# A change to a kernel

A Trainium2 kernel in raw Bass for eight cores. Each change is traced through the code before it is run; then its result is given, and at the end why.

## The inputs

From the reference program:

~~~python
kernel_name = 'mk_xattn_ffn_d2_seqx_r8_2c94a7'
~~~

The reference program's inputs, by name, type and shape, before any split over the cores:

~~~text
x: float32 [32, 128, 128]
ctx_1024: float32 [32, 128, 128]
L0_xattn_Wq: float32 [128, 128]
L0_xattn_bq: float32 [128]
L0_xattn_Wk: float32 [128, 128]
L0_xattn_bk: float32 [128]
L0_xattn_Wv: float32 [128, 128]
L0_xattn_bv: float32 [128]
L0_xattn_Wo: float32 [128, 128]
L0_xattn_bo: float32 [128]
L0_ffn_clip_x: float32 [1]
L0_ffn_clip_down: float32 [1]
L0_ffn_w_gate: float32 [352, 128]
L0_ffn_w_up: float32 [352, 128]
L0_ffn_w_down: float32 [128, 352]
L1_xattn_Wq: float32 [128, 128]
L1_xattn_Wk: float32 [128, 128]
L1_xattn_Wv: float32 [128, 128]
L1_xattn_bv: float32 [128]
L1_xattn_Wo: float32 [128, 128]
L1_xattn_bo: float32 [128]
L1_ffn_gate_w: float32 [16, 128]
L1_ffn_expert_bias: float32 [16]
L1_ffn_w1: float32 [16, 128, 128]
L1_ffn_w2: float32 [16, 128, 128]
L1_ffn_w3: float32 [16, 128, 128]
L1_ffn_sw1: float32 [128, 128]
L1_ffn_sw2: float32 [128, 128]
L1_ffn_sw3: float32 [128, 128]
~~~

## The kernel

This version passes the check below. Parts that the changes do not touch are left out, as marked.

~~~python
from contextlib import ExitStack, contextmanager
import concourse.bass as bass
from concourse import mybir
F32 = mybir.dt.float32
F16 = mybir.dt.float16
BF16 = mybir.dt.bfloat16
ALU = mybir.AluOpType
ACT = mybir.ActivationFunctionType
AX = mybir.AxisListType
P = 128
B = 32
S = 128
D = 128
# ... lines 14 to 17 left out
CB = 4
CT = CB * S
NC = B // CB
CORES = 8
OWN = NC // CORES
OB = B // CORES
# ... lines 24 to 29 left out
R = HG * DK
MROW = 3 * R
# ... lines 32 to 36 left out
MSCALE = 1024.0
# ... lines 38 to 51 left out
def build(nc, x, ctxT, w, consts, outT):
    ds = bass.ds
    with ExitStack() as top:
# ... lines 55 to 58 left out
        X = sb("X", [P, B, D])
# ... lines 60 to 62 left out
        CMX = sb("CMX", [P, NC])
# ... lines 64 to 86 left out
        KPB = sb("KPB", [P, 2, NG, CT], F16)
        KP = [KPB[:, u] for u in range(2)]
# ... lines 89 to 99 left out
        def chunk_root(dve, moments, b, step):
            nc.vector.tensor_copy(MEAN[:, :], moments[:, b:b + CB, 0])
            nc.vector.tensor_scalar(VAR[:, :], moments[:, b:b + CB, 1], EPS, None, ALU.add).then_inc(step, 1)
            dve.wait_ge(step, 2)
            nc.vector.tensor_tensor(NWS[:, :], RSTD[:, :], RSTD[:, :], ALU.mult).then_inc(step, 1)
            dve.wait_ge(step, 3)
            nc.vector.scalar_tensor_tensor(NWS[:, :], NWS[:, :], -0.5, VAR[:, :], ALU.mult, ALU.mult).then_inc(step, 1)
            dve.wait_ge(step, 4)
            nc.vector.scalar_tensor_tensor(RSTD[:, :], NWS[:, :], 1.5, RSTD[:, :], ALU.add, ALU.mult).then_inc(step, 1)
            dve.wait_ge(step, 5)
        def own_power(pool, step):
            pool.wait_ge(step, 1)
            nc.gpsimd.tensor_tensor(RSTD[:, :], VAR[:, :], CONST[:, 1, :], ALU.pow).then_inc(step, 1)
        q_hi, q_lo, k_hi, k_lo = range(4)
        RING_V = 3
        V_SLOT1 = NC % RING_V
        def k_stores(scratch, u):
            rows = scratch.rearrange("(m n d) t -> m d n t", n=3, d=DK)
            return [(rows[:, :, n, :], HL[:, u, part, :]) for n, part in ((0, k_hi), (2, k_hi), (1, k_lo))]
        def q_stores(scratch, u):
            rows = scratch.rearrange("(m n d) t -> m d n t", n=3, d=DK)
            return [(rows[:, :, n, :], HL[:, u, part, :]) for n, part in ((0, q_hi), (1, q_hi), (2, q_lo))]
        def k_loads(scratch, u):
            return [(KP[u][0:MROW, :, :], scratch.rearrange("(g r) t -> r g t", g=NG))]
        def q_loads(scratch, u):
            rows = scratch.rearrange("(g h r) t -> h r g t", g=NG, h=HG)
            step = MROW // HG
# ... lines 127 to 134 stand in the diff
            first = L == 0
            nb = B if first else OB
            chunks = nb // CB
            TL = 3 if first else OB
            if first:
                PIECES = [(4 * c + p - (5 if c else 9), c, p) for c in range(chunks) for p in range(4)]
                PIECES += [(4 * chunks + p - 5, chunks, p) for p in (K_PIECE, V_PIECE)]
            else:
                PIECES = []
            order = {(c, p): n for n, (_, c, p) in enumerate(PIECES)}
            at_step = {}
            for step, c, p in PIECES:
                at_step.setdefault(0 if first and step == -1 else step, []).append((c, p))
            LOWS = [(c, p) for _, c, p in PIECES if p in (K_PIECE, Q_PIECE)]
            low_order = {cp: n for n, cp in enumerate(LOWS)}
            START = -12 if first else 0
# ... lines 151 to 158 stand in the diff
                return 2 * half if b < TL else 0
            def piece_bank(c, p):
                if first and (c, p) == (1, V_PIECE):
                    return bank[6]
                return bank[(0, 1, 6, 5)[p]] if first and c == 0 else bank[5]
            def q_slot(c):
                return c % 2
            def v_slot(c):
                return c % RING_V if first else V_SLOT1
            with ExitStack() as own:
                def osb(name, shape, dt=F32):
                    return own.enter_context(nc.sbuf_tensor(f"{name}{L}", shape, dt))
                XN = osb("XN", [P, 2, CB, D])
                XNT = osb("XNT", [P, 2, CT])
                PT = osb("PT", [P, 2, NG, HG * S])
                OT = osb("OT", [P, 2, 2 * S])
                M = osb("M", [P, 2, H])
                MT = osb("MT", [H, 2, S], F16)
                REC = osb("REC", [P, 2, H])
                OQ = osb("OQ", [P, 2, D])
                OF = osb("OF", [P, 2, S])
                if first:
                    CX = osb("CX", [P, 2, CT])
                    NWT = osb("NWT", [P, 2, 2, CB])
                    w_raw = osb("w_raw", [P, n_w])
                    w_in, w_split = sem("expert_weights_loaded"), sem("expert_weights_split")
                    cx_in = [sem(f"ctx_loaded{u}") for u in range(2)]
# ... lines 186 to 189 left out
                xn0, biased = sem(f"x_normed_{t}"), sem(f"x_biased_{t}")
                piece_mm, kept, low = (sem(f"{n}_{t}") for n in ("piece_mm", "piece_kept", "low_made"))
                stored_q = [sem(f"q_stored{u}_{t}") for u in range(2)]
                prob_in = [sem(f"probs_operands_loaded{u}_{t}") for u in range(2)]
                s_mm, maxed = sem(f"scores_ready_{t}"), sem(f"maxima_taken_{t}")
                m_turned, m_kept = sem(f"maxima_turned_{t}"), sem(f"maxima_kept_{t}")
                m_in = [sem(f"maxima_row_loaded{u}_{t}") for u in range(2)]
                st_mm, exped = sem(f"scores_T_ready_{t}"), sem(f"probs_ready_{t}")
                pv, ot_kept, turned = sem(f"pv_done_{t}"), sem(f"out_T_kept_{t}"), sem(f"out_turned_{t}")
                recd, normed = sem(f"denominators_inverted_{t}"), sem(f"out_normalised_{t}")
                of_turned, of_kept = sem(f"out_F_turned_{t}"), sem(f"out_F_kept_{t}")
                proj, added = sem(f"out_projected_{t}"), sem(f"residual_added_{t}")
                otz = sem(f"out_bank_zeroed_{t}")
                root = sem(f"own_root_{t}")
                NPROB = (1 if first else 0) + HG
                def wait(eng, semaphore, value):
                    if value > 0:
                        eng.wait_ge(semaphore, value)
                def alive(b):
                    return 0 <= b < nb
                def late(s):
                    return not first and s == nb
                with nc.Block() as block:
                    @block.sync
                    def _(sp):
                        def load_ctx(c):
                            if c >= 2:
# ... lines 217 to 222 stand in the diff
                            else:
                                sp.wait_ge(kept, 4)
                            for n, (dst, src) in enumerate(stores):
                                if n == len(stores) - 1:
                                    if first:
                                        sp.wait_ge(low, low_order[c, piece] + 1)
                                    else:
                                        sp.wait_ge(low, 2)
                                sp.dma_start(dst, src).then_inc(done, 16)
                        def store_k(c):
                            store(c, K_PIECE, k_stores(k_scratch[c % 2], q_slot(c)), stored_k[c % 2])
                        def store_q(c):
                            store(c, Q_PIECE, q_stores(q_scratch[c % 2], q_slot(c)), stored_q[c % 2])
                        def load_k(c):
                            u = q_slot(c)
                            sp.wait_ge(stored_k[u], 48 * (c // 2 + 1))
                            if c < 2:
                                sp.wait_ge(rows_set[c], 1)
                            else:
                                sp.wait_ge(st_mm, ((c - 1) * CB) * NG)
                            for dst, src in k_loads(k_scratch[u], u):
                                sp.dma_start(dst, src).then_inc(prob_in[u], 16)
                        def load_q(c):
                            u = q_slot(c)
                            sp.wait_ge(stored_q[u], 48 * (c // 2 + 1))
                            if first and c < 2:
                                sp.wait_ge(zeroed[c], 1)
                            elif first:
                                sp.wait_ge(st_mm, ((c - 1) * CB) * NG)
                            for dst, src in q_loads(q_scratch[u], u):
                                sp.dma_start(dst, src).then_inc(prob_in[u], 16)
                        def store_maxima(b):
                            u, tok = q_slot(b // CB), slice(b % CB * S, (b % CB + 1) * S)
                            sp.wait_ge(m_kept, b + 1)
# ... lines 257 to 267 stand in the diff
                                    load_ctx(c)
                                if first and s == (0 if c == 1 else 4 * c - 4):
                                    store_k(c)
                                if first and c < chunks:
                                    if s == 4 * c - 2:
                                        load_k(c)
                                    if s == 4 * c - 1:
                                        store_q(c)
                                    if s == 4 * c:
                                        load_q(c)
                            if not first and s == 0:
                                store_q(0)
# ... lines 280 to 285 stand in the diff
                        if first:
                            load_k(chunks)
                            u = q_slot(chunks)
                            sp.wait_ge(prob_in[u], 16 * (NPROB * (chunks // 2) + 1))
                    @block.gpsimd
                    def _(pool):
                        count = [0]
                        def link(ins):
                            count[0] += 1
                            ins.then_inc(pstep, 1)
                            pool.wait_ge(pstep, count[0])
                        def normalise(which, moments, aggregated, c, out, done):
                            b = slice(c * CB, (c + 1) * CB)
                            full = [P, CB, D]
                            var, mean = moments[:, b, 1], moments[:, b, 0]
                            v, r = NWT[:, which, 0, :], NWT[:, which, 1, :]
                            pool.wait_ge(aggregated, (c + 1) * CB)
                            link(nc.gpsimd.tensor_tensor(v, var, CONST[:, 0, :], ALU.add))
                            link(nc.gpsimd.tensor_tensor(r, v, CONST[:, 1, :], ALU.pow))
                            link(nc.gpsimd.tensor_tensor(v, v, r, ALU.mult))
                            link(nc.gpsimd.tensor_tensor(v, v, r, ALU.mult))
                            link(nc.gpsimd.tensor_tensor(v, v, CONST[:, 1, :], ALU.mult))
                            link(nc.gpsimd.tensor_tensor(v, v, CONST[:, 2, :], ALU.add))
                            link(nc.gpsimd.tensor_tensor(r, r, v, ALU.mult))
                            link(nc.gpsimd.tensor_tensor(out, X[:, b, :], mean.unsqueeze(2).to_broadcast(full), ALU.subtract))
                            nc.gpsimd.tensor_tensor(out, out, r.unsqueeze(2).to_broadcast(full), ALU.mult).then_inc(done, 1)
                        def normalise_in(c):
                            if c >= 2:
                                pool.wait_ge(piece_mm, order[c - 2, XT_PIECE] + 1)
                            pool.wait_ge(xn0, c)
                            normalise(0, MV0, agg0, c, XN[:, c % 2], xn0)
                        def normalise_out(c):
                            normalise(1, MV1, agg1, c, XOWN[:, :, :] if c == 0 else X[:, c * CB:(c + 1) * CB, :], xn1)
                        def add_bias(c):
                            if first and c == 0:
                                pool.wait_ge(biases_made, 1)
                            pool.wait_ge(xn0, c + 1 if first else OB)
                            xs = X[:, c * CB:(c + 1) * CB, :]
                            nc.gpsimd.tensor_tensor(xs, xs, BO[:, L, :].unsqueeze(1).to_broadcast([P, CB, D]),
                                                    ALU.add).then_inc(biased, 1)
                        def split_weights(n):
                            a, b = (("w1", "sw1"), ("w3", "sw3"), ("w2", "sw2"))[n]
                            hi, lo = (part[:, n * n_w:(n + 1) * n_w] for part in (w_hi, w_lo))
                            pool.wait_ge(w_in, 32 * (n + 1))
                            nc.gpsimd.tensor_copy(hi, w_raw[:, :]).then_inc(w_split, 1)
                            pool.wait_ge(w_split, 2 * n + 1)
                            nc.gpsimd.tensor_tensor(lo, w_raw[:, :], hi, ALU.subtract).then_inc(w_split, 1)
                        def load_weights(n):
                            a, b = (("w1", "sw1"), ("w3", "sw3"), ("w2", "sw2"))[n]
                            if n:
                                pool.wait_ge(w_split, 2 * n)
                            raw = w_raw[:, :].rearrange("p (e i) -> p e i", i=D)
                            pool.dma_start(raw[:, 0:E, :], w[a]).then_inc(w_in, 16)
                            pool.dma_start(raw[:, E, :], w[b]).then_inc(w_in, 16)
                        if first:
# ... lines 341 to 346 stand in the diff
                                        normalise_in(c)
                                    if s == 4 * c - 2:
                                        add_bias(c)
                                    if c < chunks - 1 and s == 4 * c + CB + TL + 3:
                                        normalise_out(c)
                                for n in range(3):
                                    if s == 4 + 8 * n:
                                        load_weights(n)
                                    if s == 7 + 8 * n:
                                        split_weights(n)
                            own_power(pool, last_root)
                        else:
                            own_power(pool, root)
                            add_bias(0)
                    @block.tensor
                    def _(pe):
                        def piece(c, p):
                            n = order[c, p]
                            u = q_slot(c)
                            out = piece_bank(c, p)
                            if not first or n >= 4 and (c, p) != (1, V_PIECE):
                                wait(pe, kept, n)
                                wait(pe, low, sum(order[cp] < n for cp in LOWS))
                            if first and (c, p) == (1, V_PIECE):
                                pe.wait_ge(kept, order[0, XT_PIECE] + 1)
                            if p == XT_PIECE:
                                for j in range(CB):
                                    pe.wait_ge(xn0, c + 1 if first else j + 1)
# ... lines 375 to 387 left out
                        def scores(b, half):
# ... lines 389 to 391 left out
                            if at < 4:
                                wait(pe, maxed, 2 * b + half - (1 if b < TL else 0))
# ... lines 394 to 408 left out
                        def scores_T(b, g):
                            c = b // CB
                            u, tok = q_slot(c), slice(b % CB * S, (b % CB + 1) * S)
                            if g == 0 and b == 0:
                                pe.wait_ge(maxed, 2 * TL if first else 2 * (nb - 1))
# ... lines 414 to 420 left out
                            nc.tensor.matmul(bank[2 + g % 2], KP[u][0:MROW + 1, g, tok], QD[u][0:MROW + 1, g, :, tok],
                                             start=first, stop=True).then_inc(st_mm, 1)
                        def turn_maxima(b):
                            pe.wait_ge(maxed, 2 * b + 2)
                            wait(pe, m_kept, b)
                            wait(pe, normed, b - TL)
# ... lines 427 to 445 left out
                        def turn_out(b):
                            pe.wait_ge(ot_kept, b + 1)
                            wait(pe, m_kept, min(b + TL + 1, nb))
# ... lines 449 to 453 left out
                        def turn_normed(b):
                            pe.wait_ge(normed, b + 1)
                            wait(pe, added, b)
                            if first and b == 0:
                                pe.wait_ge(biases_made, 1)
                            nc.tensor.transpose(bank[7][:, 0:S], OQ[:, b % 2, :], identf).then_inc(of_turned, 1)
                        def project_out(b):
                            pe.wait_ge(of_kept, b + 1)
                            nc.tensor.matmul(bank[7][:, S:S + D], OF[:, b % 2, :], WO[:, L, :],
                                             start=True, stop=True).then_inc(proj, 1)
                        def turn_biases():
                            pe.wait_ge(made, 1)
                            for l in range(2):
                                nc.tensor.matmul(bank[7][:, l * D:(l + 1) * D], BVW[:, l, :], WO[:, l, :], start=True, stop=False)
                                ins = nc.tensor.matmul(bank[7][:, l * D:(l + 1) * D], onesf[0:1, :], bor[:, l, :],
                                                       start=False, stop=True)
                            ins.then_inc(biases_mm, 1)
                        if first:
                            pe.wait_ge(const_made, 1)
                            warm(WARM_START)
                            pe.wait_ge(packed_in, 16 * len(packed_loads))
                        else:
                            warm(WARM_L1)
                            for n, half in enumerate(HALVES):
                                for j in (2 * n, 2 * n + 1):
                                    pe.wait_ge(xn0, j + 1)
                                    ins = nc.tensor.transpose(bank[5 + n][:, j % 2 * S:(j % 2 + 1) * S], XN[:, 0, j, :], identf)
                                ins.then_inc(piece_mm, 1)
                                warm(WARM_STEP)
                            for n, half in enumerate(HALVES):
                                pe.wait_ge(kept, n + 1)
                                nc.tensor.matmul(bank[4 + n][:, 0:CT // 2], WQ[:, 1, :], XNT[:, 0, half],
                                                 start=True, stop=True).then_inc(piece_mm, 1)
                        for s in range(START, LAST):
# ... lines 488 to 493 stand in the diff
                                warm(WARM_STEP)
                            if alive(t_):
                                scores_T(t_, 0)
                            if alive(o - 2):
                                project_out(o - 2)
                            if alive(t_):
                                scores_T(t_, 1)
                            if alive(s - 1) and not late(s):
                                turn_maxima(s - 1)
                            if alive(o):
                                product_v(o)
                            if alive(s):
                                scores(s, 1)
                            if alive(t_):
                                scores_T(t_, 2)
                            if first and 0 <= s < TL:
                                warm(WARM_FILL)
                            if late(s):
                                turn_maxima(s - 1)
                            for c, p in at_step.get(s, []):
                                piece(c, p)
                            if first and s == LAST - 1:
                                pe.wait_ge(maxed, 2 * nb)
# ... lines 517 to 523 stand in the diff
                            if alive(o - 1):
                                turn_normed(o - 1)
                            if alive(o):
                                turn_out(o)
                    @block.scalar
                    def _(act):
                        def keep_piece(c, p):
                            u = q_slot(c)
                            weights = 1 if not first or c == chunks else 0
                            act.wait_ge(piece_mm, order[c, p] + 1)
                            src = piece_bank(c, p)
                            if p == XT_PIECE:
                                ins = nc.scalar.copy(XNT[:, u, :], src)
                            if p in (K_PIECE, Q_PIECE):
                                part, bias = (k_hi, 1) if p == K_PIECE else (q_hi, 0)
                                if first and c >= 2:
                                    if p == K_PIECE:
                                        act.wait_ge(stored_k[u], 48 * (c // 2))
                                        act.wait_ge(spread, c - 1)
                                    else:
                                        act.wait_ge(stored_q[u], 48 * (c // 2))
                                        act.wait_ge(s_mm, 2 * (c - 1) * CB)
                                ins = nc.scalar.activation(HL[:, u, part, :], src, ACT.Identity,
                                                           bias=bqk[:, weights, bias:bias + 1])
                            if p == V_PIECE:
                                if first and c == 0:
                                    act.wait_ge(ones_set, 2)
                                if first and c >= RING_V:
# ... lines 552 to 558 left out
                            wait(act, pv, 2 * (b - 2) + g // 2 + 1)
                            nc.scalar.activation(PT[:, b % 2, g, :], bank[2 + g % 2], ACT.Exp, scale=SCALE).then_inc(exped, 1)
                        def keep_maxima(b):
                            act.wait_ge(m_turned, b + 1)
                            wait(act, m_in[b % 2], 16 * (b // 2))
                            nc.scalar.mul(MT[:, b % 2, :], bank[6][0:H, 0:S], -1.0 / MSCALE).then_inc(m_kept, 1)
                        def keep_out_T(b):
                            act.wait_ge(pv, 2 * b + 2)
                            wait(act, turned, b - 1)
                            nc.scalar.copy(OT[:, b % 2, :], bank[4][:, 0:2 * S]).then_inc(ot_kept, 1)
                        def keep_out_F(b):
                            act.wait_ge(of_turned, b + 1)
                            wait(act, proj, b - 1)
                            nc.scalar.copy(OF[:, b % 2, :], bank[7][:, 0:S]).then_inc(of_kept, 1)
                        if first:
                            for dst, src in packed_loads:
                                act.dma_start(dst, src).then_inc(packed_in, 16)
                            for dst, src in clip_loads:
                                act.dma_start(dst, src).then_inc(clips_in, 16)
                            act.wait_ge(const_made, 1)
                            nc.scalar.activation(SIG[:, 0:1], onesf[:, 0:1], ACT.Exp)
                        else:
                            for n, half in enumerate(HALVES):
                                act.wait_ge(piece_mm, n + 1)
                                nc.scalar.copy(XNT[:, 0, half], bank[5 + n][:, 0:CT // 2]).then_inc(kept, 1)
                            for n, half in enumerate(HALVES):
                                act.wait_ge(piece_mm, 2 + n + 1)
                                nc.scalar.activation(HL[:, 0, q_hi, half], bank[4 + n][:, 0:CT // 2], ACT.Identity,
# ... lines 587 to 593 stand in the diff
                                probs(t_, 0)
                                probs(t_, 1)
                            if alive(s - 1) and not late(s):
                                keep_maxima(s - 1)
                            if alive(o):
                                keep_out_T(o)
                            if alive(t_):
                                probs(t_, 2)
                            if late(s):
# ... lines 603 to 609 stand in the diff
                                nc.scalar.activation(SIG[:, :], clips[:, :], ACT.Exp, scale=-1.0).then_inc(expd, 1)
                            if alive(o - 1):
                                keep_out_F(o - 1)
                            if alive(t_):
                                probs(t_, 3)
                        if first:
                            ffn_weights_act(act)
                    @block.vector
                    def _(dve):
                        def stats_in(b):
                            if b % CB == 0:
                                dve.wait_ge(x_in[b // CB], 16)
                            nc.vector.bn_stats(STATS[:, 0, b, :], X[:, b, :]).then_inc(st0, 1)
                        def moments_in(b):
                            dve.wait_ge(st0, b + 1)
                            nc.vector.bn_aggr(MV0[:, b, :], STATS[:, 0, b, :]).then_inc(agg0, 1)
                        def make_low(c, p):
                            weights = 1 if not first or c == chunks else 0
                            u = q_slot(c)
                            part, bias = (k_hi, 1) if p == K_PIECE else (q_hi, 0)
                            dve.wait_ge(kept, order[c, p] + 1)
                            nc.vector.scalar_tensor_tensor(HL[:, u, part + 1, :], piece_bank(c, p), bqk[:, weights, bias:bias + 1],
                                                           HL[:, u, part, :], ALU.add, ALU.subtract).then_inc(low, 1)
                        def spread_k(c):
                            u = q_slot(c)
                            dve.wait_ge(kept, order[c, K_PIECE] + 1)
                            if c >= 2:
# ... lines 637 to 650 left out
                        def maxima(b, half):
# ... lines 652 to 655 left out
                            nc.vector.tensor_reduce(M[:, b % 2, 2 * HG * half:2 * HG * (half + 1)],
                                                    PS[:, at:at + 1024].rearrange("p (h t) -> p h t", t=S),
                                                    AX.X, ALU.max).then_inc(maxed, 1)
                        def residual(b):
# ... lines 660 to 662 left out
                            nc.vector.tensor_tensor(X[:, b, :], bank[7][:, S:S + D], X[:, b, :], ALU.add).then_inc(added, 1)
                        def stats_out(b):
                            dve.wait_ge(added, b + 1)
                            nc.vector.bn_stats(STATS[:, 1, b, :], X[:, b, :]).then_inc(st1, 1)
# ... lines 667 to 669 left out
                        def chunk_max(c):
                            dve.wait_ge(xn1, c + 1)
                            src = XOWN[:, :, :] if c == 0 else X[:, c * CB:(c + 1) * CB, :]
# ... lines 673 to 675 left out
                        def normalise_own():
                            chunk_root(dve, MV0, 0, root)
                            for b in range(OB):
                                ins = nc.vector.tensor_scalar(XN[:, 0, b, :], X[:, b, :], MEAN[:, b:b + 1],
                                                              RSTD[:, b:b + 1], ALU.subtract, ALU.mult)
                                if not first or b == OB - 1:
                                    ins.then_inc(xn0, 1)
# ... lines 683 to 690 left out
                        for s in range(START, LAST):
                            o = s - TL - 1
                            if first and s == START + OB:
                                prepare_biases(dve)
                            if s == (START + OB if first else nb):
                                wait(dve, maxed, 0 if first else 2 * nb)
                                nc.vector.memset(bank[4][:, 0:2 * S], 0.0).then_inc(otz, 1)
                            if alive(o - 1):
                                normalise(o - 1)
                            if alive(s):
                                maxima(s, 0)
                            if alive(o - 2):
                                residual(o - 2)
                            for b in stats_step.get(s, []):
                                stats_in(b)
                            if alive(o - 2):
                                stats_out(o - 2)
                            if alive(s):
                                maxima(s, 1)
                            for b in stats_step.get(s, []):
                                moments_in(b)
                                if b == OB - 1:
                                    dve.wait_ge(agg0, OB)
                                    normalise_own()
                            if alive(o - 2):
                                moments_out(o - 2)
                            for c in range(chunks + 1 if first else 0):
                                if s == (4 * c - 4 if c > 1 else (-8, TL)[c]):
                                    spread_k(c)
                            for c, p in at_step.get(s, []):
                                if (c, p) in low_order:
                                    make_low(c, p)
                            if first:
# ... lines 724 to 736 stand in the diff
                            chunk_root(dve, MV1, c * CB, last_root)
                            dve.wait_ge(xn1, chunks - 1)
                            for b in range(c * CB, nb):
                                ins = nc.vector.tensor_scalar(X[:, b, :], X[:, b, :], MEAN[:, b - c * CB:b - c * CB + 1],
                                                              RSTD[:, b - c * CB:b - c * CB + 1], ALU.subtract, ALU.mult)
                            ins.then_inc(xn1, 1)
                            chunk_max(c)
        SIG = sb("SIG", [P, 2])
        SW = sb("SW", [P, 2 * NI + 1])
        SWX = sb("SWX", [P, 2 * NI])
        SACT = sb("SACT", [P, 2])
        INV = sb("INV", [P, 2])
        AMX = sb("AMX", [P, 2, 2])
        WGT = sb("WGT", [P, 2, INNER], BF16)
        WDT = sb("WDT", [P, NI, D], BF16)
        SDB = sb("SDB", [P, D])
        WR = sb("WR", [P, 2 * NI, D])
        WDR = sb("WDR", [P, INNER])
        clips = sb("clips", [P, 2])
        ISW = sb("ISW", [P, 2 * NI + 1])
        sd_diag = sb("sd_diag", [P, D])
        packed_in, ffn_in, clips_in = (sem(f"{n}_loaded") for n in ("packed", "ffn_weights", "clips"))
        x_in = [sem(f"x_loaded{n}") for n in range(NC)]
        zeroed = [sem(f"operands_zeroed{u}") for u in range(2)]
        rows_set = [sem(f"maxima_scale_set{u}") for u in range(2)]
        ones_set, padded, made = sem("ones_set"), sem("short_tiles_padded"), sem("bias_operands_made")
        const_made = sem("constants_made")
        biases_mm, biases_made = sem("biases_mm"), sem("biases_made")
# ... lines 765 to 772 left out
        for k, name in enumerate(("w_gate", "w_up")):
            ffn_loads.append((WR[:, NI * k:NI * k + whole, :],
                              w[name][0:P * whole, :].rearrange("(i p) d -> p i d", p=P)))
            ffn_loads.append((WR[0:ROWS[-1], NI * k + whole, :], w[name][P * whole:INNER, :]))
        ffn_loads += later_loads
        def prepare_vector(dve):
            nc.vector.memset(CONST[:, 0, :], EPS)
            nc.vector.memset(CONST[:, 1, :], -0.5)
            nc.vector.memset(CONST[:, 2, :], 1.5)
            nc.vector.memset(onesf[:, :], 1.0).then_inc(const_made, 1)
            nc.vector.memset(WR[ROWS[-1]:P, NI - 1:2 * NI:NI, :], 0.0).then_inc(padded, 1)
        def prepare_biases(dve):
            dve.wait_ge(packed_in, 16 * len(packed_loads))
            for L in range(2):
                ins = nc.vector.tensor_scalar(BVW[:, L, :], identf, 0.0, bvc[:, L:L + 1], ALU.mult, ALU.add)
            ins.then_inc(made, 1)
        def warm(matmuls):
            for _ in range(matmuls):
                nc.tensor.matmul(bank[7][:, 3 * P:4 * P], onesf[:, :], onesf[:, :], start=True, stop=True)
        def prepare_biases(dve):
            dve.wait_ge(packed_in, 16 * len(packed_loads))
            for L in range(2):
                ins = nc.vector.tensor_scalar(BVW[:, L, :], identf, 0.0, bvc[:, L:L + 1], ALU.mult, ALU.add)
            ins.then_inc(made, 1)
        def prepare_pool(pool, root):
            nc.gpsimd.memset(VR[:, :, :, :, :], 0.0).then_inc(ones_set, 1)
            pool.wait_ge(ones_set, 1)
            nc.gpsimd.memset(VR[:, :, :, :, DK:VW], 1.0).then_inc(ones_set, 1)
            pool.wait_ge(ones_set, 2)
            nc.gpsimd.memset(KP[0][MROW:MROW + 1, :, :], MSCALE).then_inc(rows_set[0], 1)
# ... lines 803 to 811 stand in the diff
                count[0] += 1
                ins.then_inc(chain, 1)
            def linked():
                dve.wait_ge(chain, count[0])
            def largest():
                dve.wait_ge(ffn_in, 16 * len(ffn_loads))
                dve.wait_ge(padded, 1)
                link(nc.vector.tensor_reduce(SW[:, 0:2 * NI], WR[:, :, :], AX.X, ALU.max, apply_absolute_value=True))
            def largest_down():
                link(nc.vector.tensor_reduce(SW[:, 2 * NI:], WDR[:, :], AX.X, ALU.max, apply_absolute_value=True))
            def scales():
                linked()
                link(nc.vector.tensor_scalar(SW[:, :], SW[:, :], 1.0 / QMAX, None, ALU.mult))
            def inverses():
                linked()
                link(nc.vector.reciprocal(ISW[:, :], SW[:, :]))
            def round_tiles(k):
                def stage():
                    linked()
                    for m in range(k * NI, (k + 1) * NI):
                        rows = WR[0:ROWS[m % NI], m, :]
                        ins = nc.vector.tensor_scalar(rows, rows, ISW[0:ROWS[m % NI], m:m + 1], MAGIC, ALU.mult, ALU.add)
                    link(ins)
                return stage
            def round_down():
                link(nc.vector.tensor_scalar(WDR[:, :], WDR[:, :], ISW[:, 2 * NI:], MAGIC, ALU.mult, ALU.add))
            def clip_tiles():
                linked()
# ... lines 840 to 879 left out
        def ffn():
# ... lines 881 to 884 left out
            with ExitStack() as own:
# ... lines 886 to 894 left out
                CM = osb("CM", [P, NI, NC])
# ... lines 896 to 922 left out
                def chunks_staged(stages):
                    for n in range(NC + max(lag for lag, _ in stages)):
                        for lag, stage in stages:
                            if 0 <= n - lag < NC:
                                stage(n - lag)
                with nc.Block() as block:
                    @block.vector
                    def _(dve):
# ... lines 931 to 935 left out
                        def row_amax(which):
                            dve.wait_ge(amax_row, which + 1)
                            nc.vector.tensor_reduce(AMX[0:1, which, 1:2], amax_bank[0:1, 0:P], AX.X,
# ... lines 939 to 949 left out
                        def maxima(n):
                            dve.wait_ge(hid, (n + 1) * LAST_TILE)
                            nc.vector.tensor_reduce(CM[:, 0:LAST_TILE, n], hidden_of(n)[:, 0:LAST_TILE, :], AX.X, ALU.max,
                                                    apply_absolute_value=True)
                        def last_maximum(n):
                            dve.wait_ge(hid_last, n + 1)
                            rows = ROWS[LAST_TILE]
                            nc.vector.tensor_reduce(CM[0:rows, LAST_TILE:, n], hidden_of(n)[0:rows, LAST_TILE:, :], AX.X,
                                                    ALU.max, apply_absolute_value=True).then_inc(maxed, 1)
                        nc.vector.tensor_reduce(AMX[:, 0, 0:1], CMX[:, :], AX.X, ALU.max).then_inc(x_max, 1)
# ... lines 960 to 967 left out
                        for n in range(NC):
# ... lines 969 to 973 left out
                        last_maximum(NC - 1)
                        dve.wait_ge(maxed, NC)
                        link(nc.vector.tensor_reduce(CMS[:, :], CM[:, :, :], AX.X, ALU.max))
                        link(nc.vector.tensor_tensor(CMS[:, :], CMS[:, :], SWX[:, NI:], ALU.mult))
                        nc.vector.tensor_reduce(AMX[:, 1, 0:1], CMS[:, :], AX.X, ALU.max).then_inc(h_max, 1)
# ... lines 979 to 995 left out
                        link(nc.vector.tensor_tensor(X[:, 0:OB, :], YB[:, :, :], X[:, 0:OB, :], ALU.add))
                        for b in range(OB):
                            ins = nc.vector.bn_stats(STATS[:, 0, b, :], X[:, b, :])
# ... lines 999 to 1030 left out
                    def _(pe):
# ... lines 1032 to 1062 left out
                        warm(WARM_FFN)
                        chunks_staged([(MUL, gate_up(0, 1)), (TURN, turn), (MUL, gate_up(2))])
                        for m in range(NC * NI - RING, NC * NI):
                            up_read(pe, m)
                        pe.wait_ge(silu, NC * NI)
                        whole_amax(1, h_max, h_all)
                        warm(WARM_DOWN)
# ... lines 1070 to 1077 left out
                    def _(act):
                        def round_input(n):
                            if n >= 2:
                                act.wait_ge(turned, n - 1)
                            xn = XOWN[:, :, :] if n < OWN else X[:, n * CB:(n + 1) * CB, :]
# ... lines 1083 to 1111 left out
        def moe():
# ... lines 1113 to 1120 left out
            with ExitStack() as own:
# ... lines 1122 to 1146 left out
                root = sem("own_root_moe")
# ... lines 1148 to 1156 left out
                with nc.Block() as block:
                    @block.tensor
                    def _(pe):
# ... lines 1160 to 1187 left out
                        for b in range(OB):
                            nc.tensor.matmul(ybank[:, b * S:(b + 1) * S], X[:, b, :], identf, start=b == 0,
# ... lines 1190 to 1253 left out
                    def _(pool):
                        own_power(pool, root)
# ... lines 1256 to 1261 left out
                    def _(dve):
# ... lines 1263 to 1287 left out
                        chunk_root(dve, MV1, 0, root)
                        for b in range(OB):
                            nc.vector.tensor_scalar(XN[:, b, :], X[:, b, :], MEAN[:, b:b + 1], RSTD[:, b:b + 1],
# ... lines 1291 to 1308 left out
                        link(nc.vector.tensor_reduce(CNT[:, :], SC[:, :, :], AX.X, ALU.max))
# ... lines 1310 to 1320 left out
                        link(nc.vector.tensor_reduce(CNT[:, :], EQ[:, :, :], AX.X, ALU.add))
# ... lines 1322 to 1344 left out
def kernel(**inputs):
# ... lines 1346 to 1373 left out
    for core in range(CORES):
# ... lines 1375 to 1377 left out
        fed.append({f"in_{name}": array for name, array in arrays.items()})
# ... lines 1379 to 1388 left out
~~~

## The check

Each version is built for the chip and then run in the instruction-level simulator with its race detector on. The run must end, and the outputs must be finite and agree with the reference within bounds. A version can fail by a data race, a semaphore race, a deadlock, NaN or inf, wrong values, a read of memory that it has not written, or a refusal by the build. The simulator fills memory that was never written with NaN and refuses most reads of bytes that still belong to an earlier tile.

## Change 1, to the kernel above

~~~diff
--- before.py
+++ after.py
@@ -127,8 +127,8 @@
             return [(QD[u][step * h:step * (h + 1), :, h, :], rows[h]) for h in range(HG)]
         K_PIECE, V_PIECE, XT_PIECE, Q_PIECE = range(4)
         WEIGHTS_FROM = B - 1
-        LEAD = 11
-        WARM_START, WARM_FILL, WARM_FFN, WARM_DOWN, WARM_L1, WARM_MOE = 10, 3, 5, 7, 9, 5
+        LEAD = 9
+        WARM_START, WARM_FILL, WARM_FFN, WARM_DOWN, WARM_L1, WARM_MOE = 26, 3, 5, 7, 9, 5
         WARM_AFTER_DOWN, WARM_STEP = 11, 1
         def layer(L):
             t = f"L{L}"
@@ -151,8 +151,9 @@
             HALVES = [slice(n * CT // 2, (n + 1) * CT // 2) for n in range(2)]
             stats_step = {}
             for b in range(nb if first else 0):
-                stats_step.setdefault(b - (12 if b < 2 * CB + 2 else LEAD), []).append(b)
+                stats_step.setdefault(b - 12 if b < 2 * CB else max(b - LEAD, 0), []).append(b)
             LAST = nb + TL + 3
+            X_AT = (-4, -1, 0, 1, 2, 3)
             def max_bank(b, half):
                 if not first and (b, half) == (nb - 1, 1):
                     return 4
@@ -217,6 +218,9 @@
                                 sp.wait_ge(piece_mm, order[c - 2, V_PIECE] + 1)
                             col = c % NC
                             sp.dma_start(CX[:, c % 2, :], ctxT[:, col * CT:(col + 1) * CT]).then_inc(cx_in[c % 2], 16)
+                        def load_x(n):
+                            sp.dma_start(X[:, CB * n:CB * (n + 1), :],
+                                         x[CB * n:CB * (n + 1)].rearrange("b s d -> s b d")).then_inc(x_in[n], 16)
                         def store(c, piece, stores, done):
                             if first:
                                 sp.wait_ge(kept, order[c, piece] + 1)
@@ -257,11 +261,9 @@
                             sp.dma_start(QD[u][MROW:MROW + 1, :, :, tok].rearrange("p g h t -> p (g h) t"),
                                          MT[:, b % 2, :]).then_inc(m_in[b % 2], 16)
                         if first:
-                            for n in range(NC):
-                                sp.dma_start(X[:, CB * n:CB * (n + 1), :],
-                                             x[CB * n:CB * (n + 1)].rearrange("b s d -> s b d")).then_inc(x_in[n], 16)
-                                if n < 2:
-                                    load_ctx(n)
+                            for n in range(2):
+                                load_x(n)
+                                load_ctx(n)
                         for s in range(START, LAST):
                             for c in range(chunks + first):
                                 if first and c >= 2 and s == 4 * c - 7:
@@ -280,6 +282,8 @@
                                 load_q(0)
                             if alive(s - 1):
                                 store_maxima(s - 1)
+                            if first and s in X_AT:
+                                load_x(2 + X_AT.index(s))
                             if first and 0 <= s - 8 < len(ffn_loads):
                                 dst, src = ffn_loads[s - 8]
                                 sp.dma_start(dst, src).then_inc(ffn_in, 16)
@@ -341,6 +345,9 @@
                             prepare_pool(pool, root)
                             for s in range(START, LAST + 3):
                                 if s == -3:
+                                    pool.wait_ge(xn0, 2)
+                                    nc.gpsimd.memset(KP[1][MROW:MROW + 1, :, :], MSCALE).then_inc(rows_set[1], 1)
+                                    pool.wait_ge(rows_set[1], 1)
                                     nc.gpsimd.memset(QDW[:, 1, :], 0.0).then_inc(zeroed[1], 1)
                                 for c in range(chunks):
                                     if c > 0 and s == 4 * c - 8:
@@ -488,6 +495,8 @@
                             t_, o = s - TL, s - TL - 1
                             if alive(s):
                                 scores(s, 0)
+                            if first and s == 0:
+                                pe.wait_ge(biases_made, 1)
                             if first and 0 <= s < TL:
                                 warm(WARM_FILL)
                             if not first and alive(s):
@@ -517,7 +526,7 @@
                                 pe.wait_ge(kept, len(PIECES))
                                 pe.wait_ge(low, len(LOWS))
                                 ffn_weights_tensor(pe)
-                            if first and s == 2:
+                            if first and s == -6:
                                 turn_biases()
                             if alive(t_):
                                 scores_T(t_, 3)
@@ -587,7 +596,7 @@
                                                      bias=bqk[:, 1, 0:1]).then_inc(kept, 1)
                         for s in range(START, LAST):
                             t_, o = s - TL, s - TL - 1
-                            if first and s == -5:
+                            if first and s == START:
                                 nc.scalar.activation(QDW[:, 0, :], onesf[:, 0:1].to_broadcast([P, NG * HG * CT // 2]),
                                                      ACT.Copy, scale=0.0).then_inc(zeroed[0], 1)
                             if alive(t_):
@@ -603,7 +612,7 @@
                                 keep_maxima(s - 1)
                             for c, p in at_step.get(s, []):
                                 keep_piece(c, p)
-                            if first and s == 2:
+                            if first and s == -5:
                                 act.wait_ge(biases_mm, 1)
                                 nc.scalar.copy(BO[:, :, :], bank[7][:, 0:2 * D]).then_inc(biases_made, 1)
                                 act.wait_ge(clips_in, 16 * len(clip_loads))
@@ -724,13 +733,13 @@
                                 for weight_step in weight_steps[2 * max(s - WEIGHTS_FROM, 0):2 * max(s + 1 - WEIGHTS_FROM, 0)]:
                                     weight_step()
                                 for c in range(chunks - 1):
-                                    if s == 4 * c + CB + TL + 6:
+                                    if s == 4 * c + CB + TL + 7:
                                         chunk_max(c)
                         if first:
                             for weight_step in weight_steps[2 * (LAST - WEIGHTS_FROM):]:
                                 weight_step()
                             for c in range(chunks - 1):
-                                if 4 * c + CB + TL + 6 >= LAST:
+                                if 4 * c + CB + TL + 7 >= LAST:
                                     chunk_max(c)
                             c = chunks - 1
                             dve.wait_ge(agg1, nb)
@@ -803,9 +812,6 @@
             pool.wait_ge(const_made, 1)
             pool.wait_ge(rows_set[0], 1)
             own_power(pool, root)
-            pool.wait_ge(root, 2)
-            nc.gpsimd.memset(KP[1][MROW:MROW + 1, :, :], MSCALE).then_inc(rows_set[1], 1)
-            pool.wait_ge(rows_set[1], 1)
         def ffn_weights_vector(dve):
             count = [0]
             def link(ins):
~~~

### Trace

1. The diff, hunk by hunk.
- Constants: `LEAD` 11 to 9, `WARM_START` 10 to 26 (bank 7 columns 384 to 511).
- `stats_step`: new steps for b >= 8; `X_AT` added.
- SP: `load_x(n)` defined; chunks 0 and 1 loaded up front, chunks 2 to 7 at the steps of `X_AT`; X and `x_in[n]`.
- Pool: memset of the `KP[1]` row moves from `prepare_pool` to s = -3, behind `xn0 >= 2`; `rows_set[1]`; the wait on `root >= 2` goes.
- PE: wait on `biases_made` at s = 0; `turn_biases` moves from s = 2 to s = -6; bank 7.
- ACT: zeroing of `QDW[:, 0]` from -5 to START = -12; bias copy and SIG exp from 2 to -5.
- DVE: `chunk_max(c)` from 4c+13 to 4c+14, with the tail condition.

2. Statistics and X loads. B = 32, CB = 4, NC = 8, OB = 4, TL = 3, LAST = 38. For b = 0..7 the step is b-12, so -12 to -5. Then b = 8 and b = 9 both fall at 0, b = 10 at 1, b = 11 at 2, and b = 31 at 22. Every b appears once and in order, so `st0` and `agg0` keep their meaning. `load_x` covers n = 0, 1 and then 2..7 at -4, -1, 0, 1, 2, 3, each giving its own `x_in[n]` 16. The first use of `x_in[2]` is DVE step 0, of `x_in[3]` step 3, and of `x_in[4..7]` steps 7, 11, 15, 19.

3. Can SP block before a load that DVE needs, in a cycle? At s = -4 SP runs `store_k(0)` and then `load_x(2)`; the store needs pieces kept and lows made at steps no later than -6. At s = -1 it runs `store_q(0)` and then `load_x(3)`; the Q piece of chunk 0 is at -6. At s = 0 it runs `load_q(0)`, then `store_k(1)`, then `load_x(4)`. `store_k(1)` needs `kept >= 5` and the low of (1, K), which is at step 0 (step -1 is mapped to 0). DVE reaches that low after `stats_in(8)` and `stats_in(9)`, which need only `x_in[2]`, issued at -4. At s = 1..3, `store_maxima` waits for `m_kept` 1, 2, 3, and `load_k(1)` and `store_q(1)` wait for pieces at steps 0 and 2. DVE's stats up to step 6 need at most `x_in[3]`. All loads are therefore issued without a cycle.

4. Does the later `agg0` starve Pool? `normalise_in(c)` sits at s = 4c-8 and waits `agg0 >= 4(c+1)`, reached at DVE step 4c-6. For c = 2 that is DVE step 2, for c = 3 step 6, for c = 7 step 22. PE needs the result at the XT piece, step 4c+2-5 = 4c-3, so 5, 9 and 25. Pool's next item is `add_bias(c-1)` at 4c-6; its `biased` is needed by the residuals of chunk c-1 from step 4(c-1)+6 = 4c+2. DVE step 4c-6 needs `biased` only for chunks residual by then, whose `add_bias` comes earlier in Pool's order. The margin is smaller, yet no dependency points backward.

5. `chunk_max(c)` and `normalise_out(c)`. The latter is at Pool s = 4c+10 and waits for `agg1` of DVE step 4c+9. Ahead of it stands `normalise_in(c+4)` at 4c+8, waiting for DVE step 4(c+4)-6 = 4c+10. `chunk_max(c)` on DVE at 4c+14 comes after both. With the old 4c+13 it would also have come after. Last trip: c = 5 gives 34 in the loop; c = 6 gives 38, equal to LAST, so the loop misses it and `if 4 * c + CB + TL + 7 >= LAST` runs it in the tail, once. Its `xn1 >= 7` comes from Pool s = 34, which depends on DVE step 33 at most. Each chunk's maximum is taken exactly once.

6. The moved `KP[1]` memset. Chunk 0's `xn0` comes from `normalise_own` (one increment, at b = 3, DVE step -9), chunk 1's from `normalise_in(1)` at Pool s = -4, so `xn0 >= 2` at s = -3 is met by earlier Pool work, itself needing `agg0 >= 8` at DVE step -5. `rows_set[1]` then rises and is waited on before `zeroed[1]`. Consumer: `load_k(1)` at SP s = 2 has `sp.wait_ge(rows_set[c], 1)`, and its `prob_in` increment carries the order on to the PE reads. The operand is the same row on the same engine. Whether left-out code such as `spread_k` waits on `rows_set[1]` is not visible; `spread_k(1)` is at step 3 anyway.

7. The removed `pool.wait_ge(root, 2)`. It ordered Pool after its own write of RSTD. Which later Pool operation touches RSTD? `normalise` uses NWT, and the next `own_power` waits for `last_root >= 1`, a DVE step much later, after DVE waited for `root` 2. The Trainium skill's GPSIMD page warns that consecutive Pool instructions do not synchronise the Q7 cores, but none of these instructions share bytes with RSTD. It was only a spacer.

8. Bank 7, the collision risk. On PE at s = -6, `piece(0, Q)` writes bank 5, then `turn_biases` waits `made >= 1` (DVE step -8, after `packed_in`) and writes bank 7 columns 0 to 255. ACT at -5 waits `biases_mm` and reads that bank. The PSUM page of the Trainium skill says two engines in one bank and quadrant collide even at different columns, so any `warm` in between would be a fault. PE steps -5 to -1 have no pieces: chunk 0's are -9 to -6, and (1, K) moved to 0. At s = 0, `scores(0, 0)` uses bank 0 onward (`max_bank` gives 0), then `pe.wait_ge(biases_made, 1)` precedes `warm(WARM_FILL)`. The collision is shut out there. ACT's -5 does not depend on PE's step 0, so the wait cannot lock. The longer `warm(WARM_START)` precedes `turn_biases` on the same engine.

9. Are `turn_biases` operands ready at -6? PE has waited on all of `packed_in` before the loop, and BVW comes through `made`. The loads of `WO` and `bor` are in left-out lines; `project_out` reads `WO` with no wait of its own either, which fits the packed loads but does not prove it.

10. `add_bias(0)` at Pool s = -2 now finds `biases_made` early. It rewrites X of chunk 0 after `xn0 >= 1`, so after DVE's reads in `normalise_own`. The first residual is at step 6. BO is written by ACT before `biases_made`.

11. ACT at START: `QDW[:, 0]` is zeroed from `onesf`, after `act.wait_ge(const_made, 1)`. `load_q(0)` still waits `zeroed[0]`. The exp at -5 waits `clips_in`, whose DMAs ACT issued itself, and `BO` is copied before that wait.

12. Weighing: no cycle, lost increment or unordered access appears in the printed lines. The riskiest new access is ACT's read of bank 7 at -5 beside PE's warm matmuls, closed by `pe.wait_ge(biases_made, 1)` at s = 0. What remains open is only the unseen list of packed loads. The forecast is a pass.

Verdict before the run: it passes the check (chance of passing: 88 in 100).

### Result

The version passed the check. It also gave the right result on a Trainium2 chip.

## Why change 1 passed

A near version failed with a data race:

~~~text
RaceCondition: Serialization hazard (Pool instruction with Q7 core 6 writing SBUF partitions 96-111 then Pool instruction with Q7 core 0 writing SBUF partitions 96-111): the earlier instruction is Pool instruction #18 and engine Pool is only synchronized with Pool instructions through #17 when the current instruction issues; two Q7 cores both reading, or both writing, the same 16 SBUF partitions at the same time can corrupt data and hang the Pool engine (seen on trn2 hardware). Make the Pool engine wait for the earlier instruction's completion before it issues the current one.
Earlier instruction:
[cut]
~~~

From that version to this one:

~~~diff
--- before.py
+++ after.py
@@ -346,5 +346,7 @@
                             for s in range(START, LAST + 3):
                                 if s == -3:
+                                    pool.wait_ge(xn0, 2)
                                     nc.gpsimd.memset(KP[1][MROW:MROW + 1, :, :], MSCALE).then_inc(rows_set[1], 1)
+                                    pool.wait_ge(rows_set[1], 1)
                                     nc.gpsimd.memset(QDW[:, 1, :], 0.0).then_inc(zeroed[1], 1)
                                 for c in range(chunks):
~~~

The riskiest spot is the moved memset of `KP[1][MROW:MROW + 1, :, :]`. The settled Pool rule counts Q7 cores from an operand's start partition. An instruction starting at partition 0 therefore gives partitions 96-111 to core 6, while one starting at 96 gives them to core 0. The message rejects two cores writing those partitions unless Pool has waited for the earlier instruction, whether or not any bytes are shared. The value of `MROW` is not printed; the message implies it is 96.

The near version lacked both waits around the moved memset. Its message names core 6, then core 0, with Pool synchronised only through #17 and #18 unfinished. The earlier instruction is the last multiply of `normalise_in(1)`, directly before the row memset in Pool's order, which increments `xn0` but, unlike the `link` calls before it, is not waited on. `pool.wait_ge(xn0, 2)` waits for exactly that.

The opposite pair follows at once: core 0 in the row, then core 6 in the memset of `QDW[:, 1, :]`. `pool.wait_ge(rows_set[1], 1)` separates them; no run shows that pair failing alone.

In the earlier kernel the memset stood in `prepare_pool`, with `pool.wait_ge(root, 2)` before it and the `rows_set[1]` wait after it.

The trace in hindsight. The forecast was right, but its reasons missed the main risk: step 12 chose bank 7 as riskiest. Step 6 saw that earlier Pool work meets the `xn0` wait, but not why the moved memset needs that wait.
- Step 7, "It was only a spacer": false. The `root` wait kept `own_power`, starting at partition 0, from overlapping the row memset. For this hazard two Q7 cores both writing the same 16 partitions decide, not shared bytes.
- Step 4, "Pool's next item is `add_bias(c-1)`": false for c = 3, 5 and 7, where `load_weights` follows `normalise_in` at s = 4, 12 and 20, and for c = 4 and 6, where `normalise_out(c-4)` comes before `add_bias(c-1)` at s = 10 and 18. The conclusion stands.
- Step 5, "Ahead of it stands `normalise_in(c+4)`": true only for c up to 3, since there is no chunk past 7. The conclusion stands.

The step 6 doubt about `spread_k` and the step 9 doubt about packed loads rested on left-out lines; the simulator pass settles both for the checker.

To carry over. When a Pool instruction whose operand starts at another partition is moved, compare its Q7 core map with that of the Pool instructions just before and after it, and check that a completion wait separates each pair that overlaps in 16-partition groups, even where no bytes are shared.
